# Two transformer layers: biased attention, routed feed-forward, linear attention, ternary feed-forward

A Trainium2 kernel in Tile, and a series of changes to it. Each change is traced through the code, then its result is given.

The kernel keeps 16 residual tiles `xr` in SBUF and adds every sublayer's result to them, the last one into `yo`. The first section normalises tokens into `xnT` and runs two masked feed-forward experts. The second walks 16 units of head group and 512-token block, where TensorE forms scores from high and low halves of Q and K, VectorE finds the row maxima, ScalarE takes exponentials, and each unit is interleaved with the preparation of the next under a fixed PE order. The last sections run chunked linear attention with a carried state `S` and a feed-forward with ternary weights. Semaphores are derived from tile accesses, and pools with a fixed number of slots per tag (`psa`, `psb`, `psc` in PSUM) bound how far work runs ahead.

## The inputs

The reference program's inputs, by name, type and shape:

~~~text
L0_attn_x: float32 [1, 2048, 512]
L0_attn_Wqkv: float32 [512, 1536]
L0_attn_bqkv: float32 [1536]
L0_attn_Wo: float32 [512, 512]
L0_attn_bo: float32 [512]
L0_ffn_Wg: float32 [2, 512]
L0_ffn_W0a: float32 [1024, 512]
L0_ffn_b0a: float32 [1024]
L0_ffn_W0b: float32 [512, 1024]
L0_ffn_b0b: float32 [512]
L0_ffn_W1a: float32 [1024, 512]
L0_ffn_b1a: float32 [1024]
L0_ffn_W1b: float32 [512, 1024]
L0_ffn_b1b: float32 [512]
L1_attn_log_decay: float32 [16]
L1_attn_Wq: float32 [512, 512]
L1_attn_Wk: float32 [512, 512]
L1_attn_Wv: float32 [512, 512]
L1_attn_Wo: float32 [512, 512]
L1_attn_Wg1: float32 [512, 32]
L1_attn_Wg2: float32 [32, 512]
L1_attn_norm_w: float32 [512]
L1_ffn_w1: float32 [1408, 512]
L1_ffn_w2: float32 [1408, 512]
L1_ffn_w3: float32 [512, 1408]
~~~

## The kernel

This version passes the check below.

~~~python
from contextlib import ExitStack
import concourse.bass as bass
import concourse.tile as tile
from concourse import mybir
from concourse.bass import ds, ts
from concourse.masks import make_identity
from concourse._compat import with_exitstack
F32 = mybir.dt.float32
F32R = mybir.dt.float32r
AF = mybir.ActivationFunctionType
ALU = mybir.AluOpType
AX = mybir.AxisListType
PSUM = bass.MemoryType.PSUM
P = 128
N = 2048
H = 512
KC = H // P
NT = N // P
SB = 512
NSB = N // SB
LB = 256
TPS = SB // P
NH = 16
HD = H // NH
HPG = P // HD
NG = NH // HPG
F0 = 1024
FC0 = F0 // P
F1 = 1408
FC1 = F1 // P
LN_EPS = 1e-5
RMS_EPS = 1e-5
Q_EPS = 1e-8
MASKED = -1e30
SLOPES = [1.0 / 2 ** (k / 2) for k in range(NH)]
@with_exitstack
def block_kernel(
    ctx: ExitStack,
    tc: tile.TileContext,
    x: bass.AP,
    Wqkv: bass.AP,
    bqkv: bass.AP,
    Wo0: bass.AP,
    bo: bass.AP,
    WgT: bass.AP,
    W0aT: bass.AP,
    b0a: bass.AP,
    W0bT: bass.AP,
    b0b: bass.AP,
    W1aT: bass.AP,
    b1a: bass.AP,
    W1bT: bass.AP,
    b1b: bass.AP,
    ld: bass.AP,
    Wq: bass.AP,
    Wk: bass.AP,
    Wv: bass.AP,
    Wo1: bass.AP,
    Wg1: bass.AP,
    Wg2: bass.AP,
    norm_w: bass.AP,
    w1T: bass.AP,
    w2T: bass.AP,
    w3T: bass.AP,
    out: bass.AP,
):
    nc = tc.nc
    ctx.enter_context(nc.allow_non_contiguous_dma(reason="bias and decay vectors laid along partitions"))
    const = ctx.enter_context(tc.tile_pool(name="const", bufs=1))
    resid = ctx.enter_context(tc.tile_pool(name="resid", bufs=1))
    wide = ctx.enter_context(tc.tile_pool(name="wide", bufs=1))
    lnp = ctx.enter_context(tc.tile_pool(name="lnp", bufs=2))
    psa = ctx.enter_context(tc.tile_pool(name="psa", bufs=4, space=PSUM))
    psb = ctx.enter_context(tc.tile_pool(name="psb", bufs=2, space=PSUM))
    psc = ctx.enter_context(tc.tile_pool(name="psc", bufs=2, space=PSUM))
    def ps_a():
        return psa.tile([P, 512], F32, tag="a", name="ps_a")
    def ps_b():
        return psb.tile([P, 512], F32, tag="b", name="ps_b")
    def ps_c():
        return psc.tile([P, 512], F32, tag="c", name="ps_c")
    xr = [resid.tile([P, H], F32, tag=f"x{t}", name=f"x{t}") for t in range(NT)]
    def load_x(tiles):
        for t in tiles:
            nc.sync.dma_start(out=xr[t], in_=x[ts(t, P), :])
    load_x(range(TPS))
    ident = const.tile([P, P], F32, tag="ident", name="ident")
    make_identity(nc, ident)
    neg_half = const.tile([P, NH], F32, tag="neg_half", name="neg_half")
    nc.gpsimd.memset(neg_half, -0.5)
    def columns(ap, n, tag):
        t = const.tile([P, n], F32, tag=tag, name=tag)
        nc.gpsimd.dma_start(out=t, in_=ap.rearrange("(c p) -> p c", p=P))
        return t
    def rows(pool, ap, tag):
        t = pool.tile([P, ap.shape[0]], F32, tag=tag, name=tag)
        nc.gpsimd.dma_start(out=t, in_=ap.partition_broadcast(P))
        return t
    def layernorm_T(t, xT, tl):
        stats = lnp.tile([P, 6], F32, tag="stats", name="stats")
        nc.vector.bn_stats(stats, xr[t])
        mv = lnp.tile([P, 2], F32, tag="mv", name="mv")
        nc.vector.bn_aggr(mv, stats)
        ve = lnp.tile([P, 1], F32, tag="ve", name="ve")
        nc.vector.tensor_scalar(ve, mv[:, 1:2], LN_EPS, None, ALU.add)
        rstd = lnp.tile([P, 1], F32, tag="rstd", name="rstd")
        nc.gpsimd.tensor_tensor(rstd, ve, neg_half[:, 0:1], ALU.pow)
        xn = lnp.tile([P, H], F32, tag="xn", name="xn")
        nc.vector.tensor_scalar(xn, xr[t], mv[:, 0:1], rstd, ALU.subtract, ALU.mult)
        pt = ps_b()
        for c in range(KC):
            nc.tensor.transpose(pt[:, ts(c, P)], xn[:, ts(c, P)], ident)
        nc.scalar.copy(xT[:, :, ts(tl, P)], pt.rearrange("p (c n) -> p c n", c=KC))
    xnT = []
    with tc.tile_pool(name="fw", bufs=1) as fw, tc.tile_pool(name="fh", bufs=1) as fh, tc.tile_pool(
        name="ft", bufs=3
    ) as ft:
        wg = fw.tile([P, KC, 2], F32, tag="wg", name="wg")
        nc.sync.dma_start(out=wg, in_=WgT.rearrange("(c p) e -> p c e", p=P))
        wa, wb = [], []
        for e, (a, b) in enumerate(((W0aT, W0bT), (W1aT, W1bT))):
            at = fw.tile([P, KC, F0], F32, tag=f"wa{e}", name=f"wa{e}")
            for c in range(KC):
                nc.sync.dma_start(out=at[:, c, :], in_=a[ts(c, P), :])
            bt = fw.tile([P, FC0, H], F32, tag=f"wb{e}", name=f"wb{e}")
            for c in range(0, FC0, 2):
                nc.sync.dma_start(
                    out=bt[:, c : c + 2, :], in_=b[ds(c * P, 2 * P), :].rearrange("(c p) h -> p c h", p=P)
                )
            wa.append(at)
            wb.append(bt)
        load_x(range(TPS, NT))
        ba = [columns(b0a, FC0, "b0a"), columns(b1a, FC0, "b1a")]
        bb = [rows(fw, b0b, "b0b"), rows(fw, b1b, "b1b")]
        bo_r = rows(fw, bo, "bo")
        for sb in range(NSB):
            xT = wide.tile([P, KC, SB], F32, tag=f"w{sb}", name=f"xnT{sb}")
            xnT.append(xT)
            masks = []
            for tl in range(TPS):
                t = sb * TPS + tl
                layernorm_T(t, xT, tl)
                nc.gpsimd.tensor_tensor(xr[t], xr[t], bo_r, ALU.add)
                pg = ps_b()
                for c in range(KC):
                    nc.tensor.matmul(
                        pg[:, 0:2], xT[:, c, ts(tl, P)], wg[:, c, :], start=(c == 0), stop=(c == KC - 1)
                    )
                lg = ft.tile([P, 2], F32, tag="lg", name="lg", bufs=2)
                nc.vector.tensor_copy(lg, pg[:, 0:2])
                mk = ft.tile([P, 2], F32, tag=f"mk{tl}", name="mk", bufs=2)
                nc.vector.tensor_tensor(mk[:, 0:1], lg[:, 0:1], lg[:, 1:2], ALU.is_ge)
                nc.vector.tensor_scalar(mk[:, 1:2], mk[:, 0:1], -1.0, 1.0, ALU.mult, ALU.add)
                masks.append(mk)
            for e in range(2):
                hT = fh.tile([P, FC0, SB], F32, tag=f"h{e}", name=f"hT{e}")
                for f in range(FC0):
                    ph = ps_a()
                    for c in range(KC):
                        nc.tensor.matmul(
                            ph, wa[e][:, c, ts(f, P)], xT[:, c, :], start=(c == 0), stop=(c == KC - 1)
                        )
                    if e == 0:
                        nc.scalar.activation(hT[:, f, :], ph, AF.Gelu, bias=ba[0][:, f : f + 1])
                    else:
                        nc.vector.tensor_scalar(hT[:, f, :], ph, ba[1][:, f : f + 1], 0.0, ALU.add, ALU.max)
                for tl in range(TPS):
                    t = sb * TPS + tl
                    po = ps_c()
                    for f in range(FC0):
                        nc.tensor.matmul(
                            po, hT[:, f, ts(tl, P)], wb[e][:, f, :], start=(f == 0), stop=(f == FC0 - 1)
                        )
                    oe = ft.tile([P, H], F32, tag="oe", name="oe")
                    nc.vector.tensor_tensor(oe, po, bb[e], ALU.add)
                    nc.vector.scalar_tensor_tensor(
                        xr[t], oe, masks[tl][:, e : e + 1], xr[t], ALU.mult, ALU.add
                    )
    with tc.tile_pool(name="ac", bufs=1) as ac, tc.tile_pool(name="aw", bufs=1) as aw, tc.tile_pool(
        name="ast", bufs=1
    ) as ast, tc.tile_pool(name="apt", bufs=8) as apt, tc.tile_pool(name="asm", bufs=2) as asm:
        bqk = columns(bqkv[0 : 2 * H], 2 * NG, "bqk")
        bv = rows(ac, bqkv[2 * H : 3 * H], "bv")
        scale = float(1.0 / HD**0.5)
        TW = SB + P
        dist = ac.tile([P, TW], F32, tag="dist", name="dist")
        nc.gpsimd.iota(
            dist, pattern=[[1, TW]], base=0, channel_multiplier=-1, allow_small_or_imprecise_dtypes=True
        )
        nc.gpsimd.affine_select(
            out=dist[:, SB:],
            in_=dist[:, SB:],
            pattern=[[-1, P]],
            compare_op=ALU.is_ge,
            fill=MASKED,
            base=0,
            channel_multiplier=1,
        )
        miss = ac.tile([P, TPS, 4], F32, tag="miss", name="miss")
        nc.gpsimd.iota(
            miss[:, :, 0:3],
            pattern=[[0, TPS], [SB, 3]],
            base=-3 * SB - SB // 2,
            channel_multiplier=1,
            allow_small_or_imprecise_dtypes=True,
        )
        nc.gpsimd.iota(
            miss[:, :, 3:4],
            pattern=[[P, TPS], [0, 1]],
            base=-SB - SB // 2,
            channel_multiplier=1,
            allow_small_or_imprecise_dtypes=True,
        )
        kpos = ac.tile([P, NT], F32, tag="kpos", name="kpos")
        nc.gpsimd.iota(
            kpos,
            pattern=[[P, NT]],
            base=-12 * P - SB // 2,
            channel_multiplier=1,
            allow_small_or_imprecise_dtypes=True,
        )
        kbias = ac.tile([P, NH, NT], F32, tag="kbias", name="kbias")
        for h in range(NH):
            nc.vector.tensor_scalar(kbias[:, h, :], kpos, SLOPES[h], None, ALU.mult)
        pick32 = asm.tile([P, HPG, P], F32, tag="junk", name="pick32", bufs=1)
        nc.gpsimd.memset(pick32, 0.0)
        for base in (0, -HPG):
            nc.gpsimd.affine_select(
                out=pick32,
                in_=pick32,
                pattern=[[-1, HPG], [0, P]],
                compare_op=ALU.not_equal,
                fill=1.0,
                base=base,
                channel_multiplier=1,
            )
        pick = ac.tile([P, HPG, P], F32R, tag="pick", name="pick")
        nc.vector.tensor_copy(pick, pick32)
        later32 = asm.tile([P, P], F32, tag="junk", name="later32", bufs=1)
        nc.gpsimd.memset(later32, 0.0)
        nc.gpsimd.affine_select(
            out=later32,
            in_=later32,
            pattern=[[1, P]],
            compare_op=ALU.is_ge,
            fill=MASKED,
            base=0,
            channel_multiplier=-1,
        )
        later = ac.tile([P, P], F32R, tag="later", name="later")
        nc.vector.tensor_copy(later, later32)
        ident_r = ac.tile([P, P], F32R, tag="ident_r", name="ident_r")
        nc.vector.tensor_copy(ident_r, ident)
        mq = ac.tile([P, TPS, P], F32, tag="mq", name="mq")
        nc.gpsimd.memset(mq, 0.0)
        group = {}
        unit = {}
        def open_group(g):
            w3 = aw.tile([P, KC, 3, P], F32, tag="wqkv", name="wqkv")
            for k in range(3):
                nc.sync.dma_start(
                    out=w3[:, :, k, :],
                    in_=Wqkv[:, ds(k * H + g * P, P)].rearrange("(c p) e -> p c e", p=P),
                )
            wo = aw.tile([P, H], F32, tag="wo", name="wo")
            for k, hh in enumerate((0, 2, 1, 3)):
                nc.sync.dma_start(out=wo[ts(k, HD), :], in_=Wo0[ds(g * P + hh * HD, HD), :])
            bias, gone = [], ac.tile([P, HPG, TPS, 4], F32, tag="gone", name="gone", bufs=2)
            for hh in range(HPG):
                slope = SLOPES[g * HPG + hh] / scale
                bt = ac.tile([P, TW], F32, tag=f"bias{hh}", name=f"bias{hh}")
                nc.vector.tensor_scalar(bt, dist, slope, None, ALU.mult)
                nc.vector.tensor_scalar(gone[:, hh], miss, slope, None, ALU.mult)
                bias.append(bt)
            group[g] = {"w3": w3, "wo": wo, "bias": bias, "gone": gone, "K": {}, "v": {}}
        def project(g, sb):
            gr = group[g]
            w3 = gr["w3"]
            def stack(k, pp):
                b = bqk[:, k * NG + g : k * NG + g + 1]
                hi = ast.tile([P, SB], F32R, tag=f"hi{k}", name=f"hi{k}")
                nc.scalar.activation(hi, pp, AF.Identity, bias=b)
                lo = ast.tile([P, SB], F32R, tag=f"lo{k}", name=f"lo{k}")
                nc.vector.scalar_tensor_tensor(lo, pp, b, hi, ALU.add, ALU.subtract)
                st = ast.tile(
                    [P, HPG, SB], F32R, tag=f"st{k}", name=("Qs", "Ks")[k], bufs=(2, 5)[k]
                )
                for r, half in enumerate(((hi, hi, lo, lo), (hi, lo, hi, lo))[k]):
                    for hh in range(HPG):
                        nc.sync.dma_start(
                            out=st[ts(r, HD), hh, :].bitcast(F32), in_=half[ts(hh, HD), :].bitcast(F32)
                        )
                return st
            def qk(k):
                def step():
                    pp = ps_a()
                    for c in range(KC):
                        nc.tensor.matmul(
                            pp, w3[:, c, k, :], xnT[sb][:, c, :], start=(c == 0), stop=(c == KC - 1)
                        )
                    st = stack(k, pp)
                    if k == 0:
                        unit[g, sb] = {"Q": st}
                    else:
                        gr["K"][sb] = st
                return step
            def values():
                pv = ps_a()
                for tl in range(TPS):
                    for c in range(KC):
                        nc.tensor.matmul(
                            pv[:, ts(tl, P)],
                            xnT[sb][:, c, ts(tl, P)],
                            w3[:, c, 2, :],
                            start=(c == 0),
                            stop=(c == KC - 1),
                        )
                v = ast.tile([P, TPS, 2, 3, HD], F32, tag="v", name="v", bufs=5)
                nc.gpsimd.memset(v[:, :, :, 1, :], 1.0)
                for half in range(2):
                    nc.vector.tensor_tensor(
                        v[:, :, :, 2 * half, :],
                        pv.rearrange("p (t h d) -> p t h d", t=TPS, h=HPG)[:, :, 2 * half : 2 * half + 2, :],
                        bv[:, ds(g * P + half * 2 * HD, 2 * HD)]
                        .rearrange("p (h d) -> p h d", h=2)
                        .unsqueeze(1)
                        .to_broadcast([P, TPS, 2, HD]),
                        ALU.add,
                    )
                gr["v"][sb] = v
            return [qk(1), qk(0), values]
        def maxima(g, sb):
            un, gr = unit[g, sb], group[g]
            mx = asm.tile([P, HPG, TPS, 4], F32, tag="mx", name="mx")
            def one(hh, il, ch):
                def step():
                    w = SB if ch < sb else (il + 1) * P
                    off = 0 if ch < sb else TW - w
                    ps = ps_a()
                    nc.tensor.matmul(
                        ps[:, 0:w], un["Q"][:, hh, ts(il, P)], gr["K"][ch][:, hh, 0:w], start=True, stop=True
                    )
                    junk = asm.tile([P, SB], F32, tag="junk", name="junk", bufs=1)
                    c = 3 - sb + ch
                    nc.vector.tensor_tensor_reduce(
                        out=junk[:, 0:w],
                        in0=ps[:, 0:w],
                        in1=gr["bias"][hh][:, ds(off, w)],
                        scale=1.0,
                        scalar=-3e38,
                        op0=ALU.add,
                        op1=ALU.max,
                        accum_out=mx[:, hh, il, c : c + 1],
                    )
                return step
            def close():
                lo = 3 - sb
                nc.vector.tensor_tensor(mx[:, :, :, lo:], mx[:, :, :, lo:], gr["gone"][:, :, :, lo:], ALU.add)
                nm = asm.tile([P, HPG, TPS], F32, tag="nm", name="nm")
                nc.vector.tensor_reduce(nm, mx[:, :, :, lo:], AX.X, ALU.max, negate=True)
                nh = asm.tile([P, HPG, TPS], F32R, tag="nh", name="nh")
                nc.vector.tensor_copy(nh, nm)
                for half in range(2):
                    dst = mq[:, :, half * HPG : (half + 1) * HPG].rearrange("p t h -> p h t")
                    if half == 0:
                        nc.vector.tensor_copy(dst, nh)
                    else:
                        nc.vector.tensor_tensor(dst, nm, nh, ALU.subtract)
                pm = ps_a()
                for il in range(TPS):
                    nc.tensor.transpose(pm[:, ts(il, P)], mq[:, il, :], ident)
                mr = asm.tile([P, SB], F32R, tag="mr", name="mr")
                nc.scalar.copy(mr, pm)
                un["mr"] = mr
            steps = [one(hh, il, ch) for ch in range(sb + 1) for hh in range(HPG) for il in range(TPS)]
            return steps + [close]
        def attend(g, sb):
            un, gr = unit[g, sb], group[g]
            nj = TPS * (sb + 1)
            pT = {}
            po = []
            def expo(jb, hh):
                def step():
                    r = max(0, jb - TPS * sb)
                    cols = ds(r * P, SB - r * P)
                    ps = ps_b()
                    nc.tensor.matmul(
                        ps[:, cols],
                        gr["K"][jb // TPS][:, hh, ts(jb % TPS, P)],
                        un["Q"][:, hh, cols],
                        start=True,
                        stop=False,
                    )
                    if jb >= TPS * sb:
                        nc.tensor.matmul(ps[:, ts(r, P)], ident_r, later, start=False, stop=False)
                    nc.tensor.matmul(ps[:, cols], pick[:, hh, :], un["mr"][:, cols], start=False, stop=True)
                    pt = apt.tile([P, SB], F32, tag="pT", name="pT")
                    rel = jb - TPS * sb + 12
                    nc.scalar.activation(
                        pt[:, cols],
                        ps[:, cols],
                        AF.Exp,
                        bias=kbias[:, g * HPG + hh, rel : rel + 1],
                        scale=scale,
                    )
                    pT[jb, hh] = pt
                return step
            def weigh(jb):
                def step():
                    if jb == 0:
                        po.extend([ps_c(), ps_c()])
                    r = max(0, jb - TPS * sb)
                    cols = ds(r * P, SB - r * P)
                    v = gr["v"][jb // TPS][:, jb % TPS].rearrange("p b k d -> p (b k d)")
                    for hh, at in enumerate((0, 3 * HD, HD, 4 * HD)):
                        nc.tensor.matmul(
                            po[hh // 2][ds(64 * (hh % 2), 64), cols],
                            v[:, ds(at, 2 * HD)],
                            pT.pop((jb, hh))[:, cols],
                            start=(jb == 0),
                            stop=(jb == nj - 1),
                        )
                return step
            def norm():
                den = asm.tile([P, SB], F32, tag="den", name="den", bufs=1)
                rows_of = ((0, 0, HD), (1, HD, 0), (0, 2 * HD, 3 * HD), (1, 3 * HD, 2 * HD))
                aoT = asm.tile([P, SB], F32, tag="aoT", name="aoT", bufs=1)
                for bank, at, sums in rows_of:
                    nc.scalar.copy(den[ds(at, HD), :], po[bank][ds(sums, HD), :])
                    nc.vector.tensor_copy(aoT[ds(at, HD), :], po[bank][ds(at, HD), :])
                nc.vector.reciprocal(den, den)
                nc.vector.tensor_tensor(aoT, aoT, den, ALU.mult)
                un["aoT"] = aoT
            def out_proj(il):
                def step():
                    t = sb * TPS + il
                    py = ps_a()
                    nc.tensor.matmul(py, un["aoT"][:, ts(il, P)], gr["wo"], start=True, stop=True)
                    nc.vector.tensor_tensor(xr[t], py, xr[t], ALU.add)
                return step
            steps = []
            for jb in range(nj):
                steps += [expo(jb, hh) for hh in range(HPG)]
                if jb:
                    steps.append(weigh(jb - 1))
            steps += [weigh(nj - 1), norm]
            return steps, [out_proj(il) for il in range(TPS)]
        units = [(g, sb) for g in range(NG) for sb in range(NSB)]
        def prepare(n):
            g, sb = units[n]
            if sb == 0:
                open_group(g)
            for s in project(g, sb):
                yield s
            for s in maxima(g, sb):
                yield s
        order = ctx.enter_context(ExitStack())
        order.enter_context(tc.manual_schedule(engines={mybir.EngineType.PE}))
        for s in prepare(0):
            s()
        late = []
        for n, (g, sb) in enumerate(units):
            steps, tail = attend(g, sb)
            other = prepare(n + 1) if n + 1 < len(units) else iter(())
            n_other = 3 + 16 * (units[n + 1][1] + 1) + 1 if n + 1 < len(units) else 0
            todo = late
            done = 0
            for i, s in enumerate(steps):
                s()
                if i >= 4 and todo:
                    todo.pop(0)()
                while done < n_other * (i + 1) // len(steps):
                    next(other)()
                    done += 1
            for s in other:
                s()
            late = todo + tail
        for s in late:
            s()
        order.close()
    wproj = []
    for i, wsrc in enumerate((Wq, Wk, Wv, Wo1)):
        wt = wide.tile([P, KC, H], F32, tag=f"w{i}", name=f"wproj{i}")
        nc.sync.dma_start(out=wt, in_=wsrc.rearrange("(c p) e -> p c e", p=P))
        wproj.append(wt)
    wq, wk, wv, wo = wproj
    wg1 = const.tile([P, KC, HD], F32, tag="wg1", name="wg1")
    nc.sync.dma_start(out=wg1, in_=Wg1.rearrange("(c p) e -> p c e", p=P))
    wg2 = const.tile([HD, H], F32, tag="wg2", name="wg2")
    nc.sync.dma_start(out=wg2, in_=Wg2)
    nw = columns(norm_w, KC, "nw")
    for c in range(KC):
        nc.vector.tensor_scalar(wo[:, c, :], wo[:, c, :], nw[:, c : c + 1], None, ALU.mult)
    w123p = ctx.enter_context(tc.tile_pool(name="w123", bufs=1))
    xn2p = ctx.enter_context(tc.tile_pool(name="xn2", bufs=1))
    ones = const.tile([P, P], F32, tag="ones", name="ones")
    nc.gpsimd.memset(ones, 1.0)
    def quantize(wsrc, m, per, pool, raw, tag):
        n = wsrc.shape[0] // P
        wq = pool.tile([P, n, m], F32R, tag=tag, name=tag)
        parts = [(c, min(per, n - c)) for c in range(0, n, per)]
        sums = raw.tile([P, len(parts)], F32, tag="sums", name="sums")
        def stream(c, k):
            wr = raw.tile([P, per, m], F32, tag="raw", name="raw", bufs=2)
            nc.sync.dma_start(
                out=wr[:, 0:k, :], in_=wsrc[ds(c * P, k * P), :].rearrange("(c p) h -> p c h", p=P)
            )
            return wr
        for i, (c, k) in enumerate(parts):
            wr = stream(c, k)
            nc.vector.tensor_reduce(
                sums[:, i : i + 1],
                wr[:, 0:k, :].rearrange("p c h -> p (c h)"),
                AX.X,
                ALU.add,
                apply_absolute_value=True,
            )
        col = raw.tile([P, 1], F32, tag="col", name="col")
        nc.vector.tensor_reduce(col, sums, AX.X, ALU.add)
        pz = ps_b()
        nc.tensor.matmul(pz[:, 0:1], ones, col, start=True, stop=True)
        cut = raw.tile([P, 2], F32, tag="cut", name="cut")
        nc.vector.tensor_scalar(cut[:, 0:1], pz[:, 0:1], 1.0 / (H * F1), Q_EPS, ALU.mult, ALU.add)
        nc.vector.tensor_scalar(cut[:, 1:2], cut[:, 0:1], -0.5, None, ALU.mult)
        nc.vector.tensor_scalar(cut[:, 0:1], cut[:, 0:1], 0.5, None, ALU.mult)
        for c, k in parts:
            wr = stream(c, k)
            q = wq[:, c : c + k, :]
            nc.vector.tensor_scalar(q, wr[:, 0:k, :], cut[:, 1:2], None, ALU.is_lt)
            nc.vector.scalar_tensor_tensor(q, wr[:, 0:k, :], cut[:, 0:1], q, ALU.is_gt, ALU.subtract)
        return wq
    with tc.tile_pool(name="lc", bufs=1) as lc, tc.tile_pool(name="lq", bufs=1) as lq, tc.tile_pool(
        name="lt", bufs=2
    ) as lt:
        ldr = rows(lc, ld, "ldr")
        ldc = lc.tile([P, NG], F32, tag="ldc", name="ldc")
        ld_hg = ld.rearrange("(g hh) -> hh g", hh=HPG)
        for hh in range(HPG):
            nc.gpsimd.dma_start(out=ldc[ts(hh, HD), :], in_=ld_hg[hh].partition_broadcast(HD))
        diff = lc.tile([P, P], F32, tag="diff", name="diff")
        nc.gpsimd.iota(
            diff, pattern=[[1, P]], base=0, channel_multiplier=-1, allow_small_or_imprecise_dtypes=True
        )
        nc.vector.tensor_scalar(diff, diff, 0.0, None, ALU.max)
        dT = lc.tile([P, HPG, NG, P], F32, tag="dT", name="dT")
        for h in range(NH):
            dst = dT[:, h % HPG, h // HPG, :]
            nc.scalar.activation(dst, diff, AF.Exp, scale=ldr[:, h : h + 1])
            nc.gpsimd.affine_select(
                out=dst, in_=dst, pattern=[[1, P]], compare_op=ALU.is_ge, fill=0.0, base=0, channel_multiplier=-1
            )
        cp1 = lc.tile([P, P], F32, tag="cp1", name="cp1")
        nc.gpsimd.iota(
            cp1, pattern=[[1, P]], base=1, channel_multiplier=0, allow_small_or_imprecise_dtypes=True
        )
        qdec = lc.tile([P, NG, P], F32, tag="qdec", name="qdec")
        for g in range(NG):
            nc.scalar.activation(qdec[:, g, :], cp1, AF.Exp, scale=ldc[:, g : g + 1])
        rest = lc.tile([P, 1], F32, tag="rest", name="rest")
        nc.gpsimd.iota(
            rest, pattern=[[1, 1]], base=P - 1, channel_multiplier=-1, allow_small_or_imprecise_dtypes=True
        )
        kdec = lc.tile([P, NH], F32, tag="kdec", name="kdec")
        nc.scalar.activation(kdec, ldr, AF.Exp, scale=rest)
        cdec = lc.tile([P, NG], F32, tag="cdec", name="cdec")
        nc.scalar.activation(cdec, ldc, AF.Exp, scale=float(P))
        own = lc.tile([P, P], F32, tag="own", name="own")
        nc.gpsimd.memset(own, 0.0)
        for hh in range(HPG):
            nc.gpsimd.memset(own[ts(hh, HD), ts(hh, HD)], 1.0)
        rms_eps = lc.tile([P, 1], F32, tag="rms_eps", name="rms_eps")
        nc.gpsimd.memset(rms_eps, RMS_EPS)
        S = lc.tile([P, NG, P], F32, tag="S", name="S")
        nc.gpsimd.memset(S, 0.0)
        xn2T = []
        for lb in range(N // LB):
            sb, base = lb * LB // SB, lb * LB % SB
            if base == 0:
                xn2T.append(xn2p.tile([P, KC, SB], F32, tag=f"xn2{sb}", name=f"xn2T{sb}"))
            xT = xn2T[sb][:, :, ds(base, LB)]
            for tl in range(LB // P):
                layernorm_T(lb * LB // P + tl, xT, tl)
            if lb == 2:
                w1 = quantize(w1T, F1, 1, w123p, lc, "w1")
            qT = lq.tile([P, NG, LB], F32, tag="qT", name="qT")
            kT = lq.tile([P, NG, LB], F32, tag="kT", name="kT")
            for dst, w in ((qT, wq), (kT, wk)):
                for g in range(NG):
                    pp = ps_a()
                    for c in range(KC):
                        nc.tensor.matmul(
                            pp[:, 0:LB], w[:, c, ts(g, P)], xT[:, c, :], start=(c == 0), stop=(c == KC - 1)
                        )
                    nc.scalar.activation(dst[:, g, :], pp[:, 0:LB], AF.Silu)
            v = lq.tile([P, LB // P, H], F32, tag="v", name="v")
            for tl in range(LB // P):
                pp = ps_a()
                for c in range(KC):
                    nc.tensor.matmul(pp, xT[:, c, ts(tl, P)], wv[:, c, :], start=(c == 0), stop=(c == KC - 1))
                nc.scalar.activation(v[:, tl, :], pp, AF.Silu)
            pg1 = ps_a()
            for c in range(KC):
                nc.tensor.matmul(pg1[0:HD, 0:LB], wg1[:, c, :], xT[:, c, :], start=(c == 0), stop=(c == KC - 1))
            g1T = lq.tile([HD, LB], F32, tag="g1T", name="g1T")
            nc.vector.tensor_copy(g1T, pg1[0:HD, 0:LB])
            sg = lq.tile([P, NG, LB], F32, tag="sg", name="sg")
            for g in range(NG):
                pp = ps_a()
                nc.tensor.matmul(pp[:, 0:LB], wg2[:, ts(g, P)], g1T, start=True, stop=True)
                nc.scalar.activation(sg[:, g, :], pp[:, 0:LB], AF.Sigmoid)
            for tl in range(LB // P):
                t = lb * LB // P + tl
                tok = ts(tl, P)
                qd = lt.tile([P, NG, P], F32, tag="qd", name="qd")
                nc.gpsimd.tensor_tensor(qd, qT[:, :, tok], qdec, ALU.mult)
                pk = ps_b()
                for g in range(NG):
                    nc.tensor.transpose(pk[:, ts(g, P)], kT[:, g, tok], ident)
                kd = lt.tile([P, H], F32, tag="kd", name="kd")
                nc.vector.tensor_tensor(
                    kd.rearrange("p (h d) -> p h d", h=NH),
                    pk.rearrange("p (h d) -> p h d", h=NH),
                    kdec.unsqueeze(2).to_broadcast([P, NH, HD]),
                    ALU.mult,
                )
                pss = [ps_a() for _ in range(HPG)]
                for g in range(NG):
                    for hh in range(HPG):
                        hp = ds(hh * HD, HD)
                        nc.tensor.matmul(
                            pss[hh][:, ts(g, P)], kT[hp, g, tok], qT[hp, g, tok], start=True, stop=True
                        )
                sT = []
                for hh in range(HPG):
                    st = lt.tile([P, NG, P], F32, tag=f"sT{hh}", name=f"sT{hh}", bufs=1)
                    nc.vector.tensor_tensor(
                        st, pss[hh].rearrange("p (g c) -> p g c", g=NG), dT[:, hh, :, :], ALU.mult
                    )
                    sT.append(st)
                po = ps_c()
                for g in range(NG):
                    nc.tensor.matmul(po[:, ts(g, P)], S[:, g, :], qd[:, g, :], start=True, stop=False)
                    for hh in range(HPG):
                        nc.tensor.matmul(
                            po[ts(hh, HD), ts(g, P)],
                            v[:, tl, ds(g * P + hh * HD, HD)],
                            sT[hh][:, g, :],
                            start=False,
                            stop=True,
                        )
                if t < NT - 1:
                    pkv = ps_b()
                    for g in range(NG):
                        nc.tensor.matmul(
                            pkv[:, ts(g, P)], kd[:, ts(g, P)], v[:, tl, ts(g, P)], start=True, stop=True
                        )
                    kv = lt.tile([P, NG, P], F32, tag="kv", name="kv")
                    nc.vector.tensor_tensor(
                        kv,
                        pkv.rearrange("p (g e) -> p g e", g=NG),
                        own.unsqueeze(1).to_broadcast([P, NG, P]),
                        ALU.mult,
                    )
                    for g in range(NG):
                        nc.vector.scalar_tensor_tensor(
                            S[:, g, :], S[:, g, :], cdec[:, g : g + 1], kv[:, g, :], ALU.mult, ALU.add
                        )
                og = lt.tile([P, NG, P], F32, tag="og", name="og")
                nc.vector.tensor_tensor(og, po.rearrange("p (g c) -> p g c", g=NG), sg[:, :, tok], ALU.mult)
                sq = lt.tile([P, H], F32, tag="sq", name="sq", bufs=1)
                ogf = og.rearrange("p g c -> p (g c)")
                nc.gpsimd.tensor_tensor(sq, ogf, ogf, ALU.mult)
                pm = ps_b()
                nc.tensor.matmul(pm, own, sq, start=True, stop=True)
                rms = lt.tile([P, H], F32, tag="rms", name="rms", bufs=1)
                nc.scalar.activation(rms, pm, AF.Sqrt, bias=rms_eps, scale=1.0 / HD)
                nc.vector.reciprocal(rms, rms)
                onT = lt.tile([P, NG, P], F32, tag="onT", name="onT")
                nc.vector.tensor_tensor(onT.rearrange("p g c -> p (g c)"), ogf, rms, ALU.mult)
                py = ps_c()
                for c in range(KC):
                    nc.tensor.matmul(py, onT[:, c, :], wo[:, c, :], start=(c == 0), stop=(c == KC - 1))
                nc.vector.tensor_tensor(xr[t], py, xr[t], ALU.add)
    with tc.tile_pool(name="bc", bufs=1) as bc, tc.tile_pool(name="bh", bufs=1) as bh, tc.tile_pool(
        name="bt", bufs=2
    ) as btp:
        w2 = quantize(w2T, F1, 1, bc, btp, "w2")
        w3 = quantize(w3T, H, 3, bc, btp, "w3")
        for sb in range(NSB):
            xs = [
                wide.tile([P, KC, SB], F32R, tag=f"w{2 * (sb % 2) + i}", name=f"xs{i}{sb}") for i in range(2)
            ]
            nc.gpsimd.tensor_copy(xs[0], xn2T[sb])
            nc.vector.tensor_tensor(xs[1], xn2T[sb], xs[0], ALU.subtract)
            py = [ps_c(), ps_c(), ps_b(), ps_b()]
            def outputs(f, hid):
                for tl in range(TPS):
                    for i in range(2):
                        nc.tensor.matmul(
                            py[tl],
                            hid[i][:, ts(tl, P)],
                            w3[:, f, :],
                            start=(f == 0 and i == 0),
                            stop=(f == FC1 - 1 and i == 1),
                        )
            before = None
            for f in range(FC1):
                p1 = ps_a()
                p2 = ps_a()
                for pp, w in ((p1, w1), (p2, w2)):
                    for c in range(KC):
                        for i in range(2):
                            nc.tensor.matmul(
                                pp,
                                w[:, c, ts(f, P)],
                                xs[i][:, c, :],
                                start=(c == 0 and i == 0),
                                stop=(c == KC - 1 and i == 1),
                            )
                s1 = btp.tile([P, SB], F32, tag="s1", name="s1")
                nc.scalar.activation(s1, p1, AF.Sigmoid)
                hf = btp.tile([P, SB], F32, tag="hf", name="hf")
                nc.vector.tensor_tensor(hf, p2, s1, ALU.mult)
                hid = [bh.tile([P, SB], F32R, tag=f"hid{i}", name=f"hid{i}", bufs=3) for i in range(2)]
                nc.scalar.copy(hid[0], hf)
                nc.vector.tensor_tensor(hid[1], hf, hid[0], ALU.subtract)
                if before is not None:
                    outputs(f - 1, before)
                before = hid
            outputs(FC1 - 1, before)
            for tl in range(TPS):
                t = sb * TPS + tl
                yo = btp.tile([P, H], F32, tag="yo", name="yo")
                nc.vector.tensor_tensor(yo, py[tl], xr[t], ALU.add)
                nc.sync.dma_start(out=out[ts(t, P), :], in_=yo)
_INS = [
    ("L0_attn_x", False),
    ("L0_attn_Wqkv", False),
    ("L0_attn_bqkv", False),
    ("L0_attn_Wo", False),
    ("L0_attn_bo", False),
    ("L0_ffn_Wg", True),
    ("L0_ffn_W0a", True),
    ("L0_ffn_b0a", False),
    ("L0_ffn_W0b", True),
    ("L0_ffn_b0b", False),
    ("L0_ffn_W1a", True),
    ("L0_ffn_b1a", False),
    ("L0_ffn_W1b", True),
    ("L0_ffn_b1b", False),
    ("L1_attn_log_decay", False),
    ("L1_attn_Wq", False),
    ("L1_attn_Wk", False),
    ("L1_attn_Wv", False),
    ("L1_attn_Wo", False),
    ("L1_attn_Wg1", False),
    ("L1_attn_Wg2", False),
    ("L1_attn_norm_w", False),
    ("L1_ffn_w1", True),
    ("L1_ffn_w2", True),
    ("L1_ffn_w3", True),
]
def kernel(**inputs):
    import numpy as _np
    import concourse.bacc as _bacc
    import concourse.tile as _tile
    from concourse import mybir as _mybir
    from concourse.bass_utils import run_bass_kernel_spmd as _run
    nc = _bacc.Bacc("TRN2", target_bir_lowering=False, num_devices=1)
    arrays, args = {}, []
    for name, transposed in _INS:
        a = _np.asarray(inputs[name])
        if name == "L0_attn_x":
            a = a.reshape(N, H)
        a = _np.ascontiguousarray(a.T if transposed else a)
        arrays[f"in_{name}_dram"] = a
        args.append(nc.dram_tensor(f"in_{name}_dram", a.shape, _mybir.dt.from_np(a.dtype), kind="ExternalInput").ap())
    args.append(nc.dram_tensor("out_0_dram", (N, H), F32, kind="ExternalOutput").ap())
    with _tile.TileContext(nc) as tc:
        block_kernel(tc, *args)
    r = _run(nc, [arrays], core_ids=[0])
    return r.results[0]["out_0_dram"].reshape(1, N, H)
~~~

## The check

Each version is built for the chip and then run in the instruction-level simulator with its race detector on. The run must end, and the outputs must be finite and agree with the reference within bounds. A version can fail by a data race (a PSUM bank conflict among them), a semaphore race, a deadlock, NaN or inf, wrong values, a read of memory that it has not written, or a refusal by the build. The simulator fills memory that was never written with NaN and refuses most reads of bytes that still belong to an earlier tile. Tile gives a tile its slot at its first write; tiles of one tag take their slots in the order in which the code first writes them, while other ready work may be reordered; a deadlock over slots is found when the kernel is built.

## Change 1, to the kernel above

~~~diff
--- before.py
+++ after.py
@@ -236,7 +236,7 @@
             )
         pick = ac.tile([P, HPG, P], F32R, tag="pick", name="pick")
         nc.vector.tensor_copy(pick, pick32)
-        later32 = asm.tile([P, P], F32, tag="junk", name="later32", bufs=1)
+        later32 = ac.tile([P, P], F32, tag="later32", name="later32")
         nc.gpsimd.memset(later32, 0.0)
         nc.gpsimd.affine_select(
             out=later32,
@@ -454,8 +454,6 @@
                 yield s
             for s in maxima(g, sb):
                 yield s
-        order = ctx.enter_context(ExitStack())
-        order.enter_context(tc.manual_schedule(engines={mybir.EngineType.PE}))
         for s in prepare(0):
             s()
         late = []
@@ -477,7 +475,6 @@
             late = todo + tail
         for s in late:
             s()
-        order.close()
     wproj = []
     for i, wsrc in enumerate((Wq, Wk, Wv, Wo1)):
         wt = wide.tile([P, KC, H], F32, tag=f"w{i}", name=f"wproj{i}")
~~~

The change moves `later32` from the `junk` tag to its own tag in `ac` and removes the manual schedule of the PE around the attention section. Two things are to be checked: whether the slots of `psa`, `psb` and `psc` can always be freed when the scheduler orders the matmuls, and whether `later32` fits in SBUF beside the other tiles of the attention pools.

The steps `qk`, `values`, `one`, `close`, `out_proj` and `expo` each write a `psa` or `psb` tile and evacuate it in the same step. A unit's two `psc` tiles are first written in `weigh(0)` and last read in `norm`, which precedes the next unit's `weigh(0)`. Since one tag's tiles take slots in code order, each PSUM slot is owed only by earlier code. The one refill that waits on later code is `wo`: `open_group(g + 1)` reloads its single slot before `out_proj` of unit (g, 3) reads the old tile. Those matmuls, and the `psa` slots they wait for, need nothing from the new `wo`, so the DMA waits while other work passes it, and no circle forms. Matmuls on one bank of a tile stay in code order through tracked dependencies, so `start=True` still comes first.

`later32` takes 128 × 4 = 512 B. The attention-time pools sum to 211776 B without it: `ast` 80896, `resid` and `wide` 32768 each, `ac` 21632, `apt` 16384, `asm` 11008, and 16320 in `aw`, `lnp` and `const`. The new total of 212288 B stays below the limit of about 208 KiB.

Verdict: it passes the check.

Result: the version passed the check.

## Change 2, on top of change 1

~~~diff
--- before.py
+++ after.py
@@ -222,7 +222,7 @@
         kbias = ac.tile([P, NH, NT], F32, tag="kbias", name="kbias")
         for h in range(NH):
             nc.vector.tensor_scalar(kbias[:, h, :], kpos, SLOPES[h], None, ALU.mult)
-        pick32 = asm.tile([P, HPG, P], F32, tag="junk", name="pick32", bufs=1)
+        pick32 = ac.tile([P, HPG, P], F32, tag="pick32", name="pick32")
         nc.gpsimd.memset(pick32, 0.0)
         for base in (0, -HPG):
             nc.gpsimd.affine_select(
@@ -236,7 +236,7 @@
             )
         pick = ac.tile([P, HPG, P], F32R, tag="pick", name="pick")
         nc.vector.tensor_copy(pick, pick32)
-        later32 = ac.tile([P, P], F32, tag="later32", name="later32")
+        later32 = asm.tile([P, P], F32, tag="junk", name="later32", bufs=1)
         nc.gpsimd.memset(later32, 0.0)
         nc.gpsimd.affine_select(
             out=later32,
@@ -424,12 +424,14 @@
             def norm():
                 den = asm.tile([P, SB], F32, tag="den", name="den", bufs=1)
                 rows_of = ((0, 0, HD), (1, HD, 0), (0, 2 * HD, 3 * HD), (1, 3 * HD, 2 * HD))
-                aoT = asm.tile([P, SB], F32, tag="aoT", name="aoT", bufs=1)
                 for bank, at, sums in rows_of:
                     nc.scalar.copy(den[ds(at, HD), :], po[bank][ds(sums, HD), :])
-                    nc.vector.tensor_copy(aoT[ds(at, HD), :], po[bank][ds(at, HD), :])
                 nc.vector.reciprocal(den, den)
-                nc.vector.tensor_tensor(aoT, aoT, den, ALU.mult)
+                aoT = asm.tile([P, SB], F32, tag="aoT", name="aoT", bufs=1)
+                for bank, at, _ in rows_of:
+                    nc.vector.tensor_tensor(
+                        aoT[ds(at, HD), :], po[bank][ds(at, HD), :], den[ds(at, HD), :], ALU.mult
+                    )
                 un["aoT"] = aoT
             def out_proj(il):
                 def step():
~~~

The change swaps the homes of the two setup tiles, `pick32` to `ac` and `later32` to the `junk` tag, and fuses the copy and multiply of `aoT` in `norm`. Two things are to be checked: whether the attention pools fit in an SBUF partition once `pick32` has its own slot, and whether `later32` gives up the `junk` slot before `maxima` first writes it.

`pick32` is [P, 4, 128] fp32, 2048 B per partition, and `later32` is 512 B. `later32` leaves `ac` for the `junk` slot, which is already 2048 B wide for `maxima`, so `asm` stays at 11008 B: `mx` 512, `junk` 2048, `nm` and `nh` 256 together, `mr` 4096, `den` 2048, `aoT` 2048. `ac` goes from 22144 to 22144 − 512 + 2048 = 23680 B.

Before `asm` the open pools then hold 3776 (`const`), 32768 (`resid`), 32768 (`wide`), 4352 (`lnp`), 23680 (`ac`), 8192 (`aw`), 80896 (`ast`) and 16384 (`apt`), together 202816 B. A partition has about 208 KiB usable, so about 10,000 B are left and `asm` lacks about 1,000 B.

The `junk` slot itself would pass on correctly. `later32` is written by GpSimd, last read by `nc.vector.tensor_copy(later, later32)`, and all of that stands before the first `junk` of `maxima`. The fused `norm` reads one PSUM and one SBUF operand on the same rows. The refusal comes from placing the pool `asm`.

Verdict: the build refuses it.

Result: the version was refused by the build.

~~~text
ValueError: Not enough space for pool "asm" with 10.75 kb per partition, max_allocated=0 in MemoryType.SB. There was 9.78125 kb per partition left
  Pool allocated at kernel.py:181
  line 779, in kernel: block_kernel(tc, *args)
~~~

## Change 3, on top of change 1

~~~diff
--- before.py
+++ after.py
@@ -236,7 +236,7 @@
             )
         pick = ac.tile([P, HPG, P], F32R, tag="pick", name="pick")
         nc.vector.tensor_copy(pick, pick32)
-        later32 = ac.tile([P, P], F32, tag="later32", name="later32")
+        later32 = asm.tile([P, P], F32, tag="junk", name="later32", bufs=1)
         nc.gpsimd.memset(later32, 0.0)
         nc.gpsimd.affine_select(
             out=later32,
@@ -403,6 +403,16 @@
                         bias=kbias[:, g * HPG + hh, rel : rel + 1],
                         scale=scale,
                     )
+                    if jb >= TPS * sb:
+                        nc.gpsimd.affine_select(
+                            out=pt[:, ts(r, P)],
+                            in_=pt[:, ts(r, P)],
+                            pattern=[[1, P]],
+                            compare_op=ALU.is_ge,
+                            fill=0.0,
+                            base=0,
+                            channel_multiplier=-1,
+                        )
                     pT[jb, hh] = pt
                 return step
             def weigh(jb):
@@ -424,12 +434,14 @@
             def norm():
                 den = asm.tile([P, SB], F32, tag="den", name="den", bufs=1)
                 rows_of = ((0, 0, HD), (1, HD, 0), (0, 2 * HD, 3 * HD), (1, 3 * HD, 2 * HD))
-                aoT = asm.tile([P, SB], F32, tag="aoT", name="aoT", bufs=1)
                 for bank, at, sums in rows_of:
                     nc.scalar.copy(den[ds(at, HD), :], po[bank][ds(sums, HD), :])
-                    nc.vector.tensor_copy(aoT[ds(at, HD), :], po[bank][ds(at, HD), :])
                 nc.vector.reciprocal(den, den)
-                nc.vector.tensor_tensor(aoT, aoT, den, ALU.mult)
+                aoT = asm.tile([P, SB], F32, tag="aoT", name="aoT", bufs=1)
+                for bank, at, _ in rows_of:
+                    nc.vector.tensor_tensor(
+                        aoT[ds(at, HD), :], po[bank][ds(at, HD), :], den[ds(at, HD), :], ALU.mult
+                    )
                 un["aoT"] = aoT
             def out_proj(il):
                 def step():
~~~

The change returns `later32` to the `junk` tag, adds an `affine_select` on the diagonal block of `pt` after the exponential, and multiplies `po` by `den` directly into `aoT`. Two things are to be checked: whether the `affine_select` keeps exactly the keys not later than each query, and whether `po` and `aoT` can be released in turn with `norm` reading `po` after the reciprocal.

In the diagonal case the key tile `jb` equals the query tile `r` of block `sb`, so partition p and column f of `pt[:, ts(r, P)]` count the same 128 tokens. The select keeps f − p ≥ 0 and writes 0.0 elsewhere, so exactly the keys not later than the query remain. Columns right of the block belong to later queries, and those left of it are outside `cols`. The `later` matmul still adds −1e30 before the exponential, so masked entries are finite. `weigh` reads the tile GpSimd wrote, which tracking orders after the select.

`norm` reads `po` in four ScalarE copies and, after `reciprocal`, in four VectorE multiplies. `aoT` has one slot, and its earlier readers, four `out_proj` steps, are popped at `i` = 4 to 7, before `norm`, the last of at least 21 steps. The next unit's `weigh(0)` takes the `psc` slots after those multiplies, and `norm` waits for nothing of that unit.

`later32` is copied into `later` before `maxima` writes `junk`, and `ac` returns to 21632 B, so the attention pools total 211776 B of about 208 KiB.

Verdict: it passes the check.

Result: the version passed the check.

## Change 4, to the kernel above

~~~diff
--- before.py
+++ after.py
@@ -477,7 +477,6 @@
             late = todo + tail
         for s in late:
             s()
-        order.close()
     wproj = []
     for i, wsrc in enumerate((Wq, Wk, Wv, Wo1)):
         wt = wide.tile([P, KC, H], F32, tag=f"w{i}", name=f"wproj{i}")
~~~

The change deletes `order.close()`, so the manual schedule of the PE stays in force until `ctx` unwinds. Two things are to be checked: whether the code order of the matmuls after attention lets every `psa`, `psb` and `psc` slot be freed before its next first write, and whether `order` unwinds correctly relative to the pools `w123p` and `xn2p` entered on `ctx` after it.

After attention the PE follows the code. In linear attention `pss` takes all four `psa` slots; the four tiles before them are `sg` projections, read by Sigmoids on ScalarE, or for the second `tl` the first one's `pss`. VectorE empties `pss` into `sT`, needing no later matmul. `po` and `py` alternate on `psc`, and `pt`, `pz`, `pk`, `pkv` and `pm` on `psb`, each evacuated before the second following tile of its tag. In the last section `py` holds both `psc` and both `psb` slots for a whole `sb`, while `p1` and `p2` take two of the four `psa` slots per `f`. `outputs(f - 1, before)` needs only the previous `hid`, and the next `py` follows the `yo` adds. Each slot is owed by matmuls already issued and by engines that do not wait for later ones.

`ctx` unwinds in reverse order: `xn2p`, `w123p`, then `order`, then `psc` and the earlier pools. `order` holds only the manual schedule and no tile, so the memory pools still close last-opened first. `block_kernel` returns inside the `TileContext` block, so the manual schedule has closed before scheduling on exit.

Verdict: it passes the check.

Result: the version passed the check.

## Change 5, on top of change 4

~~~diff
--- before.py
+++ after.py
@@ -454,8 +454,6 @@
                 yield s
             for s in maxima(g, sb):
                 yield s
-        order = ctx.enter_context(ExitStack())
-        order.enter_context(tc.manual_schedule(engines={mybir.EngineType.PE}))
         for s in prepare(0):
             s()
         late = []
~~~

The change removes the `order` stack and the manual schedule of the PE, leaving the order of all matmuls to the scheduler. Two things are to be checked: whether the units' tiles in `psa`, `psb` and `psc` can always obtain slots without the fixed order, and whether accesses to the reused tile `mq` stay ordered between the `close` steps of successive units.

`psa` has four slots and `psb` and `psc` two each. Every attention step that takes a `psa` or `psb` tile also evacuates it in that step, by ScalarE or VectorE. `po` takes both `psc` slots in `weigh(0)` and gives them up in `norm`, which stands before the next unit's `weigh(0)`. One tag's tiles get slots in code order, so each request waits only on earlier code, whichever ready matmul goes first. The single `wo` slot is refilled by `open_group(g + 1)` ahead of the last `out_proj` of group g, but that step waits on nothing that needs the new `wo`, so the refill simply waits.

`mq` is one tile of `ac`, zeroed once by GpSimd. Each `close` has VectorE write columns 0 to 7 of each `mq[:, il, :]`, and four PE transposes read them into `pm`. The next `close` overwrites these columns, and access tracking makes those writes wait for the transposes. The transposes in turn wait for both of their own writes. These edges come from the accesses to the tile, not from `manual_schedule`, so removing it leaves them in force.

Verdict: it passes the check.

Result: the version passed the check.

## Change 6, on top of change 3

~~~diff
--- before.py
+++ after.py
@@ -222,7 +222,7 @@
         kbias = ac.tile([P, NH, NT], F32, tag="kbias", name="kbias")
         for h in range(NH):
             nc.vector.tensor_scalar(kbias[:, h, :], kpos, SLOPES[h], None, ALU.mult)
-        pick32 = asm.tile([P, HPG, P], F32, tag="junk", name="pick32", bufs=1)
+        pick32 = ac.tile([P, HPG, P], F32, tag="pick32", name="pick32")
         nc.gpsimd.memset(pick32, 0.0)
         for base in (0, -HPG):
             nc.gpsimd.affine_select(
@@ -236,21 +236,6 @@
             )
         pick = ac.tile([P, HPG, P], F32R, tag="pick", name="pick")
         nc.vector.tensor_copy(pick, pick32)
-        later32 = asm.tile([P, P], F32, tag="junk", name="later32", bufs=1)
-        nc.gpsimd.memset(later32, 0.0)
-        nc.gpsimd.affine_select(
-            out=later32,
-            in_=later32,
-            pattern=[[1, P]],
-            compare_op=ALU.is_ge,
-            fill=MASKED,
-            base=0,
-            channel_multiplier=-1,
-        )
-        later = ac.tile([P, P], F32R, tag="later", name="later")
-        nc.vector.tensor_copy(later, later32)
-        ident_r = ac.tile([P, P], F32R, tag="ident_r", name="ident_r")
-        nc.vector.tensor_copy(ident_r, ident)
         mq = ac.tile([P, TPS, P], F32, tag="mq", name="mq")
         nc.gpsimd.memset(mq, 0.0)
         group = {}
@@ -287,9 +272,7 @@
                 )
                 for r, half in enumerate(((hi, hi, lo, lo), (hi, lo, hi, lo))[k]):
                     for hh in range(HPG):
-                        nc.sync.dma_start(
-                            out=st[ts(r, HD), hh, :].bitcast(F32), in_=half[ts(hh, HD), :].bitcast(F32)
-                        )
+                        nc.sync.dma_start(out=st[ts(r, HD), hh, :], in_=half[ts(hh, HD), :])
                 return st
             def qk(k):
                 def step():
@@ -315,11 +298,11 @@
                             start=(c == 0),
                             stop=(c == KC - 1),
                         )
-                v = ast.tile([P, TPS, 2, 3, HD], F32, tag="v", name="v", bufs=5)
-                nc.gpsimd.memset(v[:, :, :, 1, :], 1.0)
+                v = ast.tile([P, TPS, 5, HD], F32, tag="v", name="v", bufs=5)
+                nc.gpsimd.memset(v[:, :, 2, :], 1.0)
                 for half in range(2):
                     nc.vector.tensor_tensor(
-                        v[:, :, :, 2 * half, :],
+                        v[:, :, 3 * half : 3 * half + 2, :],
                         pv.rearrange("p (t h d) -> p t h d", t=TPS, h=HPG)[:, :, 2 * half : 2 * half + 2, :],
                         bv[:, ds(g * P + half * 2 * HD, 2 * HD)]
                         .rearrange("p (h d) -> p h d", h=2)
@@ -391,8 +374,6 @@
                         start=True,
                         stop=False,
                     )
-                    if jb >= TPS * sb:
-                        nc.tensor.matmul(ps[:, ts(r, P)], ident_r, later, start=False, stop=False)
                     nc.tensor.matmul(ps[:, cols], pick[:, hh, :], un["mr"][:, cols], start=False, stop=True)
                     pt = apt.tile([P, SB], F32, tag="pT", name="pT")
                     rel = jb - TPS * sb + 12
@@ -421,11 +402,11 @@
                         po.extend([ps_c(), ps_c()])
                     r = max(0, jb - TPS * sb)
                     cols = ds(r * P, SB - r * P)
-                    v = gr["v"][jb // TPS][:, jb % TPS].rearrange("p b k d -> p (b k d)")
-                    for hh, at in enumerate((0, 3 * HD, HD, 4 * HD)):
+                    v = gr["v"][jb // TPS][:, jb % TPS]
+                    for hh, blocks in enumerate((v[:, 0:3:2], v[:, 1:3], v[:, 2:4], v[:, 2:5:2])):
                         nc.tensor.matmul(
                             po[hh // 2][ds(64 * (hh % 2), 64), cols],
-                            v[:, ds(at, 2 * HD)],
+                            blocks,
                             pT.pop((jb, hh))[:, cols],
                             start=(jb == 0),
                             stop=(jb == nj - 1),
~~~

The change drops the `later` matmul, moves `pick32` to `ac`, repacks `v` into five blocks sharing one block of ones, and removes the F32 bitcasts from the DMAs into `st`. Two things are to be checked: whether each slice `blocks` puts values and ones on the rows `norm` reads, and whether the sync queue may carry the F32R DMAs from `hi` and `lo` to `st`.

`v` now has five blocks per token tile: heads 0 and 1 in blocks 0 and 1, ones in block 2, heads 2 and 3 in blocks 3 and 4. The slices give (head 0, ones), (head 1, ones), (ones, head 2) and (ones, head 3). `po[0]` therefore has sums on rows 32 and 96 onward and `po[1]` on rows 0 and 64 onward, which is what `rows_of` names.

`hi`, `lo` and `st` are F32R tiles, and `nc.sync.dma_start` now receives them without `.bitcast(F32)`. The Trainium skill's page "DMA: Bandwidth & Descriptors" says a float32r source is read as float32, so a float32r destination always casts, and casting is allowed only on the GpSimd path. The first such DMA is built in `prepare(0)`: `qk(1)` calls `stack(1, pp)`, which copies the first 32 rows of `hi` into `Ks`. The build refuses it there.

A second fault lies in `expo`: without the `later` matmul, head 0's diagonal exponents reach about 127, beyond fp32's limit near 88.7. It would show only when instructions run, after the build has already stopped.

Verdict: the build refuses it.

Result: the version was refused by the build.

~~~text
ValueError: only gpsimd can initiate dmas that cast (dtypes that differ, or float32r to float32r), but attempted to cast in_=AP(tensor=Tile(name='hi1_1456', shape=VecI64([128, 512]), dtype=dt.float32r, base_partition=0, manual_sbuf_range=None, manual_base_name=None, donated_from=None), offset=0, ap=[[512, 32], [1, 512]], const_val=None, runtime_checks=(), dep_tracking_offset=None) to out=AP(tensor=Tile(name='Ks_1460', shape=VecI64([128, 4, 512]), dtype=dt.float32r, base_partition=0, manual_sbuf_range=None, manual_base_name=None, donated_from=None), offset=0, ap=[[2048, 32], [1, 512]], const_val=None, runtime_checks=(), dep_tracking_offset=None)
  line 770, in kernel: block_kernel(tc, *args)
  line 451, in block_kernel: s()
  line 284, in step: st = stack(k, pp)
[cut]
~~~

## Change 7, on top of change 5

~~~diff
--- before.py
+++ after.py
@@ -287,9 +287,7 @@
                 )
                 for r, half in enumerate(((hi, hi, lo, lo), (hi, lo, hi, lo))[k]):
                     for hh in range(HPG):
-                        nc.sync.dma_start(
-                            out=st[ts(r, HD), hh, :].bitcast(F32), in_=half[ts(hh, HD), :].bitcast(F32)
-                        )
+                        nc.sync.dma_start(out=st[ts(r, HD), hh, :], in_=half[ts(hh, HD), :])
                 return st
             def qk(k):
                 def step():
@@ -424,12 +422,14 @@
             def norm():
                 den = asm.tile([P, SB], F32, tag="den", name="den", bufs=1)
                 rows_of = ((0, 0, HD), (1, HD, 0), (0, 2 * HD, 3 * HD), (1, 3 * HD, 2 * HD))
-                aoT = asm.tile([P, SB], F32, tag="aoT", name="aoT", bufs=1)
                 for bank, at, sums in rows_of:
                     nc.scalar.copy(den[ds(at, HD), :], po[bank][ds(sums, HD), :])
-                    nc.vector.tensor_copy(aoT[ds(at, HD), :], po[bank][ds(at, HD), :])
                 nc.vector.reciprocal(den, den)
-                nc.vector.tensor_tensor(aoT, aoT, den, ALU.mult)
+                aoT = asm.tile([P, SB], F32, tag="aoT", name="aoT", bufs=1)
+                for bank, at, _ in rows_of:
+                    nc.vector.tensor_tensor(
+                        aoT[ds(at, HD), :], po[bank][ds(at, HD), :], den[ds(at, HD), :], ALU.mult
+                    )
                 un["aoT"] = aoT
             def out_proj(il):
                 def step():
~~~

The change issues the DMAs that fill `st` on F32R views without bitcasts, and makes `norm` multiply `po` by the reciprocal of `den` directly into `aoT`. Two things are to be checked: whether a DMA from `half` to `st` with F32R at both ends is allowed on `nc.sync`, and whether `po` is held until the multiply without stalling the slots that later units need.

In `stack`, `hi`, `lo` and `st` are all declared F32R, and the DMA that fills `st` is issued on `nc.sync`, a hardware descriptor queue. With `.bitcast(F32)` gone from both ends, source and destination are float32r. The Trainium skill's page "DMA: Bandwidth & Descriptors" states that a float32r source is read as float32, so a float32r destination always casts, even from float32r, and that a casting DMA must be issued from GpSimd. `prepare(0)` opens group 0 and runs `qk(1)` first. Its `stack(1, pp)` builds the copy from `hi[ts(0, HD), :]` to head 0 of `Ks`, and that call is refused while the kernel is being built, before any scheduling.

The new `norm` is not at fault. The multiplies read `po` after `reciprocal` and are the last use of both `psc` tiles, and the next unit's `weigh(0)` stands after them. The one `aoT` slot is freed by four `out_proj` steps, popped at `i` = 4 to 7, before the next `norm`. The DMA in `stack` alone ends the build.

Verdict: the build refuses it.

Result: the version was refused by the build.

~~~text
ValueError: only gpsimd can initiate dmas that cast (dtypes that differ, or float32r to float32r), but attempted to cast in_=AP(tensor=Tile(name='hi1_1465', shape=VecI64([128, 512]), dtype=dt.float32r, base_partition=0, manual_sbuf_range=None, manual_base_name=None, donated_from=None), offset=0, ap=[[512, 32], [1, 512]], const_val=None, runtime_checks=(), dep_tracking_offset=None) to out=AP(tensor=Tile(name='Ks_1469', shape=VecI64([128, 4, 512]), dtype=dt.float32r, base_partition=0, manual_sbuf_range=None, manual_base_name=None, donated_from=None), offset=0, ap=[[2048, 32], [1, 512]], const_val=None, runtime_checks=(), dep_tracking_offset=None)
  line 777, in kernel: block_kernel(tc, *args)
  line 458, in block_kernel: s()
  line 299, in step: st = stack(k, pp)
[cut]
~~~

## Change 8, on top of change 5

~~~diff
--- before.py
+++ after.py
@@ -424,12 +424,14 @@
             def norm():
                 den = asm.tile([P, SB], F32, tag="den", name="den", bufs=1)
                 rows_of = ((0, 0, HD), (1, HD, 0), (0, 2 * HD, 3 * HD), (1, 3 * HD, 2 * HD))
-                aoT = asm.tile([P, SB], F32, tag="aoT", name="aoT", bufs=1)
                 for bank, at, sums in rows_of:
                     nc.scalar.copy(den[ds(at, HD), :], po[bank][ds(sums, HD), :])
-                    nc.vector.tensor_copy(aoT[ds(at, HD), :], po[bank][ds(at, HD), :])
                 nc.vector.reciprocal(den, den)
-                nc.vector.tensor_tensor(aoT, aoT, den, ALU.mult)
+                aoT = asm.tile([P, SB], F32, tag="aoT", name="aoT", bufs=1)
+                for bank, at, _ in rows_of:
+                    nc.vector.tensor_tensor(
+                        aoT[ds(at, HD), :], po[bank][ds(at, HD), :], den[ds(at, HD), :], ALU.mult
+                    )
                 un["aoT"] = aoT
             def out_proj(il):
                 def step():
~~~

The change makes `norm` write `aoT` once, as `po` times the reciprocal of `den`, instead of copying `po` first and multiplying in place. Two things are to be checked: whether the `aoT` and `psc` slots can each be freed in turn when `po` is read after the reciprocal, and whether each row block of `aoT` pairs the matching blocks of `po` and `den`.

`norm` copies sums from `po` to `den` on ScalarE, inverts `den` on VectorE, and only then first writes `aoT`. Its one slot belongs to the preceding unit's tile, read by four `out_proj` steps that the loop pops at `i` = 4 to 7. A unit has at least 16 + 4 + 1 = 21 steps and `norm` is the last, so those reads stand earlier. The two `psc` slots free once the four multiplies have read `po`, and the next claim on them is `weigh(0)` of the following unit, later in the code. Nothing in `norm` waits for that unit, so no circle closes.

`weigh` puts head 0 and its sums on rows 0 and 32 of `po[0]`, and head 1 and its sums on 64 and 96. `po[1]` holds sums 2, head 2, sums 3, head 3. `rows_of` therefore fills `den` at 0, 32, 64 and 96 with sums 0, 2, 1, 3, and the multiply takes heads 0, 2, 1, 3 from the same rows. `wo` is loaded in that order. Each multiply has one PSUM and one SBUF input on equal partitions.

Verdict: it passes the check.

Result: the version passed the check.

## Change 9, on top of change 5

~~~diff
--- before.py
+++ after.py
@@ -391,8 +391,6 @@
                         start=True,
                         stop=False,
                     )
-                    if jb >= TPS * sb:
-                        nc.tensor.matmul(ps[:, ts(r, P)], ident_r, later, start=False, stop=False)
                     nc.tensor.matmul(ps[:, cols], pick[:, hh, :], un["mr"][:, cols], start=False, stop=True)
                     pt = apt.tile([P, SB], F32, tag="pT", name="pT")
                     rel = jb - TPS * sb + 12
@@ -424,12 +422,14 @@
             def norm():
                 den = asm.tile([P, SB], F32, tag="den", name="den", bufs=1)
                 rows_of = ((0, 0, HD), (1, HD, 0), (0, 2 * HD, 3 * HD), (1, 3 * HD, 2 * HD))
-                aoT = asm.tile([P, SB], F32, tag="aoT", name="aoT", bufs=1)
                 for bank, at, sums in rows_of:
                     nc.scalar.copy(den[ds(at, HD), :], po[bank][ds(sums, HD), :])
-                    nc.vector.tensor_copy(aoT[ds(at, HD), :], po[bank][ds(at, HD), :])
                 nc.vector.reciprocal(den, den)
-                nc.vector.tensor_tensor(aoT, aoT, den, ALU.mult)
+                aoT = asm.tile([P, SB], F32, tag="aoT", name="aoT", bufs=1)
+                for bank, at, _ in rows_of:
+                    nc.vector.tensor_tensor(
+                        aoT[ds(at, HD), :], po[bank][ds(at, HD), :], den[ds(at, HD), :], ALU.mult
+                    )
                 un["aoT"] = aoT
             def out_proj(il):
                 def step():
~~~

The change removes the matmul that adds `later` to the diagonal block of the scores in `expo`, and makes `norm` multiply `po` by the reciprocal of `den` straight into `aoT`. Two things are to be checked: whether `po` and `aoT` slots are freed in an order every unit can follow, and whether keys later than a query contribute nothing to `po` in `weigh`.

The multiplies in `norm` are the last readers of both `psc` tiles, and the next unit's `weigh(0)` writes that tag after them. The one `aoT` slot is released by four `out_proj` steps, popped at `i` = 4 to 7 and so before the next `norm`. These slots are owed only by earlier code.

`later` was the only term in `expo` that pushed keys after the query down, and no select on `pt` replaces it. `mr` holds the negated maximum over keys not later than the query, while `kbias` adds the key position times the slope. For head 0, slope 1.0, in unit (0, 0) at `jb` = 0, query 0 has key 0 alone in its maximum. Key 127 then gets the exponent 127 plus a difference of scaled scores. The distance term is 89 or more for 780 pairs of the diagonal block, and fp32 overflows above about 88.7.

The `AF.Exp` activation of the first `expo` step therefore produces infinities. Finite entries for later keys would also enter `po` through `weigh` and falsify the sums, but the activation comes first.

Verdict: it produces NaN or inf.

Result: the version produced NaN or inf.

~~~text
NonfiniteError: dt.float32@ps_b_1612_set:[[512, 128], [1, 512]]_acted has 771 nonfinite elements, 1.17645263671875%
~~~
